# A change to a kernel

A Trainium2 kernel in raw Bass. Each change is traced through the code before it is run; then its result is given, and at the end why.

## The inputs

From the reference program:

~~~python
kernel_name = 'mk_prb_d1_jaxref_r4_80b870'
_drawn_inputs = setup_inputs
def setup_inputs(seed: int=0):
    np.random.seed(seed)
    _w = jnp.asarray
    def _L0_attn_setup():
        import jax, jax.numpy as jnp
        import numpy as np
        HEADS = 32
        key = jax.random.key(seed)
        ks = jax.random.split(key, 5)
        H = 1024
        B, S = (2, 512)
        w_scale = 1.0 / np.sqrt(H)
        return {'x': jax.random.normal(ks[0], (B, S, H), dtype=jnp.float32), 'attn_qkvw': jax.random.normal(ks[1], (H, 3 * H), dtype=jnp.float32) * w_scale, 'attn_qkvb': jax.random.normal(ks[2], (3 * H,), dtype=jnp.float32) * 0.02, 'attn_ow': jax.random.normal(ks[3], (H, H), dtype=jnp.float32) * w_scale, 'attn_ob': jax.random.normal(ks[4], (H,), dtype=jnp.float32) * 0.02}
    _L0_attn_in = _L0_attn_setup()
    def _L0_ffn_setup():
        import jax, jax.numpy as jnp
        import numpy as np
        IN_F = 1024
        OUT_F = 1024
        RANK = 8
        NUM_EXPERTS = 64
        TOP_K = 16
        ROUTER_DIM = 16
        ALPHA = 32
        SCALING = ALPHA / TOP_K
        BOTTLENECK = NUM_EXPERTS * RANK
        key = jax.random.key(seed)
        ks = jax.random.split(key, 5)
        x = jax.random.normal(ks[0], (4, 1024, IN_F), dtype=jnp.float32)
        bound_a = float(np.sqrt(6.0 / IN_F))
        A_w = jax.random.uniform(ks[1], (BOTTLENECK, IN_F), jnp.float32, -bound_a, bound_a)
        B_w = jax.random.normal(ks[2], (OUT_F, BOTTLENECK), dtype=jnp.float32) * 0.02
        Wq_w = jax.random.normal(ks[3], (ROUTER_DIM, IN_F), dtype=jnp.float32) * 0.02
        keys = jax.random.normal(ks[4], (NUM_EXPERTS, ROUTER_DIM), dtype=jnp.float32) * 0.01
        return {'x': x, 'A_w': A_w, 'B_w': B_w, 'Wq_w': Wq_w, 'keys': keys}
    _L0_ffn_in = _L0_ffn_setup()
    _d = {'L0_attn_x': _L0_attn_in['x'], 'L0_attn_attn_qkvw': _L0_attn_in['attn_qkvw'], 'L0_attn_attn_qkvb': _L0_attn_in['attn_qkvb'], 'L0_attn_attn_ow': _L0_attn_in['attn_ow'], 'L0_attn_attn_ob': _L0_attn_in['attn_ob'], 'L0_ffn_A_w': _L0_ffn_in['A_w'], 'L0_ffn_B_w': _L0_ffn_in['B_w'], 'L0_ffn_Wq_w': _L0_ffn_in['Wq_w'], 'L0_ffn_keys': _L0_ffn_in['keys']}
    _x0 = _d['L0_attn_x']
    _d['L0_attn_x'] = jax.random.normal(jax.random.fold_in(jax.random.key(seed), 1), (1, 2048, 1024), dtype=_x0.dtype)
    del _x0
    return _d
def setup_inputs(seed=0):
    import zlib
    import numpy as np
    out = dict(_drawn_inputs(seed))
    spreads = {}
    factors = {'L0_attn_attn_qkvb': 2.833, 'L0_attn_attn_ob': 2.885}
    for name, (base, spread) in spreads.items():
        noise = np.random.default_rng([zlib.crc32(name.encode()), seed]).standard_normal(out[name].shape)
        drawn = base * np.exp(spread * noise) if base else spread * noise
        out[name] = jnp.asarray(drawn.astype(out[name].dtype))
    for name, factor in factors.items():
        out[name] = (out[name] * factor).astype(out[name].dtype)
    return out
~~~

## The kernel

This version passes the check below. Parts that the changes do not touch are left out, as marked.

~~~python
from contextlib import ExitStack
import concourse.bass as bass
from concourse import mybir
F32 = mybir.dt.float32
F32R = mybir.dt.float32r
ALU = mybir.AluOpType
ACT = mybir.ActivationFunctionType
AX_X = mybir.AxisListType.X
P = 128
T = 2048
D = 1024
HEADS = 32
HD = D // HEADS
SCALE = HD ** -0.5
EPS = 1e-5
KT = D // P
TT = T // P
NQ = 512
QB = T // NQ
CHUNK = NQ // P
EXPERTS = 64
RANK = 8
BOTTLENECK = EXPERTS * RANK
ROUTER = 16
# ... lines 25 to 31 left out
WROW = KT * P + 1
WSLOT = (KT * P // HD + 1) * HD
V_TILES = 8
V_GROUPS = (D // NQ) * (TT // V_TILES)
V_STEPS = V_GROUPS * KT
V_SLOTS = 4
PACK = 3 * HD
# ... lines 39 to 43 left out
LAST_POOL_TILES = [1, 2, 4, 5, 7, 8, 10]
LAST_POOL_ORDER = [2, 3, 4, 5, 6, 7, 8, 9, 10]
LAST_ONES_TILES = [11, 12, 13, 14, 15]
LAST = HEADS - 1
SLOTS = 3
RING = 8
LEAD = 4
TRANSPOSED_AT = TT - LEAD + 1
WIDE_FROM = (HEADS - 2, TT - LEAD)
# ... lines 53 to 62 stand in the diff
    eng.wait_ge(sem, value)
def project_inputs(nc, x, wcat, wv, vb, keys_t, qk_scr, v_scr, gate_scr, cz_scr, ehi, elo, stage, qk0, q12, k12, v01,
                   part_max0, z3_stored):
    with ExitStack() as ctx:
        def sb(name, shape, dt=F32):
            return ctx.enter_context(nc.sbuf_tensor(name, shape, dt))
        def sem(name):
            return ctx.enter_context(nc.semaphore(name))
        xhi = sb("xhi", [P, KT, T], F32R)
        xlo = sb("xlo", [P, KT, T], F32R)
        wraw = sb("wraw", [P, 2, WSLOT])
        whi = sb("whi", [P, 2, KT * P], F32R)
        wlo = sb("wlo", [P, 2, KT * P], F32R)
        ident = sb("ident", [P, P])
        keys = sb("keys", [2 * ROUTER, EXPERTS])
        vbias = v01[:, :, :, :].rearrange("p u t c -> p (u t c)")
        stats = sb("stats", [P, CHUNK, 2, 6])
        mv = sb("mv", [P, CHUNK, 2])
        std = sb("std", [P, CHUNK, 2])
# ... lines 82 to 85 left out
        ps = ctx.enter_context(nc.psum_tensor("ps_a", [P, 8, NQ], F32))
# ... lines 87 to 111 left out
        whi_done = sem("whi_done")
        wlo_done = sem("wlo_done")
        mm_ready = sem("mm_ready")
# ... lines 115 to 176 left out
        def _(sp):
            def load_w(blk, slot):
                sp.dma_start(wraw[:, slot, 0:WROW], wcat[bass.ds(blk, 1), :, :].rearrange("a p n -> (a p) n")) \
                    .then_inc(w_loaded[slot], 16)
# ... lines 181 to 184 left out
            def store_qk(blk, u):
                row = (blk - 1) * P
                for part, ev in ((0, ehi), (1, elo)):
                    sp.dma_start(qk_scr[part, bass.ds(row, P), :], ev[:, u, :]).then_inc(stored[u], 16)
# ... lines 189 to 198 left out
            sp.wait_ge(wlo_done, 1)
# ... lines 200 to 280 left out
        def _(pool):
# ... lines 282 to 308 left out
        def _(pe):
            pe.wait_ge(ident_done, 2)
            def transpose_x(n):
# ... lines 312 to 314 left out
                for k in range(KT):
                    last = pe.transpose(ps[:, 4 + 2 * (t % 2) + k // 4, (k % 4) * P:(k % 4 + 1) * P],
                                        xn[:, t, k * P:(k + 1) * P], ident[:, :])
                last.then_inc(xt_ready, 1)
            def router(c):
# ... lines 320 to 322 left out
                for k in range(KT):
                    for xx in (xhi, xlo):
                        last = pe.matmul(ps[0:2 * ROUTER, router_bank(c), :], w_router[:, k, :], xx[:, k, tk],
                                         start=(k == 0 and xx is xhi), stop=(k == KT - 1 and xx is xlo))
                last.then_inc(mm_ready, 1)
            def first_block(c, ks):
# ... lines 329 to 332 left out
                for k in ks:
                    wk = slice(k * P, (k + 1) * P)
                    for i, (w, xx) in enumerate(((whi, xhi), (whi, xlo), (wlo, xhi))):
                        last = pe.matmul(ps[:, c, :], w[:, 1, wk], xx[:, k, tk],
# ... lines 337 to 339 left out
            def project(slot, nb):
                n = 0
                tk = bass.ds(nb * NQ, NQ)
                for k in range(KT):
                    wk = slice(k * P, (k + 1) * P)
                    for w, xx in ((whi, xhi), (whi, xlo), (wlo, xhi)):
                        last = pe.matmul(ps_flat[:, tk], w[:, slot, wk], xx[:, k, tk],
# ... lines 347 to 366 left out
            for t in range(TT):
                last = pe.matmul(ps[:, 6 + t // 8, (t % 8) * EXPERTS:(t % 8 + 1) * EXPERTS],
# ... lines 369 to 372 left out
            for t in range(TT):
                last = pe.transpose(ps[0:EXPERTS, 4 + t // 4, (t % 4) * P:(t % 4 + 1) * P], sc[:, t, :], ident[:, :])
# ... lines 375 to 379 left out
            for n in range(V_STEPS):
                g, k = divmod(n, KT)
                pe.wait_ge(vlo_done, n + 1)
                for j in range(V_TILES):
# ... lines 384 to 388 left out
                    for i, (xx, w) in enumerate(((xhi, whi), (xlo, whi), (xhi, wlo))):
                        last = pe.matmul(ps[:, j, :], xx[:, k, t * P:(t + 1) * P], v_slot(w, n),
# ... lines 391 to 403 left out
            for z in range(Z_BLOCKS):
                blk = Z0 + z
                pe.wait_ge(wlo_done, blk + 1)
                for nb in range(QB):
# ... lines 408 to 413 left out
                    for k in range(KT):
                        wk, tk = slice(k * P, (k + 1) * P), slice(nb * NQ, (nb + 1) * NQ)
                        for w, xx in ((whi, xhi), (whi, xlo), (wlo, xhi)):
                            last = pe.matmul(ps[:, nb, :], w[:, (z + 1) % 2, wk], xx[:, k, tk],
# ... lines 418 to 427 left out
        def _(act):
# ... lines 429 to 436 left out
            def normalise(n):
                t = n % CHUNK
                act.wait_ge(shift_ready, n + 1)
                wait(act, xt_ready, n - CHUNK + 1)
                act.activation(xn[:, t, :], x_in[:, t, :], ACT.Identity, bias=mv[:, t, 0:1], scale=std[:, t, 1:2])                     .then_inc(xn_ready, 1)
# ... lines 442 to 457 left out
            def q_part(u, blk, nb):
                c = slice(nb * NQ, (nb + 1) * NQ)
                act.wait_ge(mm_ready, product(blk, nb))
                act.activation(ehi[:, u, c].bitcast(F32R), ps[:, nb, :], ACT.Identity,
                               bias=wraw[:, (u + 1) % 2, KT * P:WROW]).then_inc(hi_done, 1)
            def round_v(n):
                act.wait_ge(vw_loaded[n % V_SLOTS], 16 * (n // V_SLOTS + 1))
                if n < V_SLOTS:
                    act.wait_ge(mm_ready, product(Z0 - 2 + n // 2, 3))
                else:
                    act.wait_ge(v_ready, v_step(n - V_SLOTS))
                act.activation(v_slot(whi, n), v_slot(wraw, n), ACT.Copy).then_inc(vhi_done, 1)
# ... lines 470 to 500 left out
        def _(dve):
# ... lines 502 to 506 left out
            def variance(n):
# ... lines 508 to 510 left out
                wait(dve, xn_ready, n - CHUNK + 1)
# ... lines 512 to 514 left out
            def shift(n):
                t = n % CHUNK
                dve.wait_ge(std_ready, n + 1)
                dve.reciprocal(std[:, t, 1:2], std[:, t, 0:1]).then_inc(rstd_done, 1)
                dve.wait_ge(rstd_done, n + 1)
                dve.tensor_scalar(mv[:, t, 0:1], mv[:, t, 0:1], std[:, t, 1:2], -1.0, ALU.mult, ALU.mult)                     .then_inc(shift_ready, 1)
            def rest_x(n):
                dve.wait_ge(xhi_done, n + 1)
                tok = slice(n * P, (n + 1) * P)
                dve.tensor_tensor(xlo[:, :, tok], transposed(n % CHUNK), xhi[:, :, tok].bitcast(F32), ALU.subtract)                     .then_inc(xlo_done, 1)
            def router_query(c):
                dve.wait_ge(mm_ready, product(0, c))
                dve.tensor_copy(qr_t[:, c * NQ:(c + 1) * NQ], ps[0:2 * ROUTER, router_bank(c), :]).then_inc(lo_done, 1)
# ... lines 528 to 541 left out
            def rest(u, blk):
                for nb in range(QB):
                    c = slice(nb * NQ, (nb + 1) * NQ)
                    dve.wait_ge(hi_done, hi_count(blk, nb))
                    dve.scalar_tensor_tensor(out=elo[:, u, c].bitcast(F32R), in0=ps[:, nb, :],
                                             scalar=wraw[:, (u + 1) % 2, KT * P:WROW], in1=ehi[:, u, c],
                                             op0=ALU.add, op1=ALU.subtract).then_inc(lo_done, 1)
# ... lines 549 to 587 left out
            dve.tensor_copy(gate_t, ps[0:EXPERTS, 4:8, :].rearrange("p b n -> p (b n)")).then_inc(gate_t_ready, 1)
# ... lines 589 to 593 left out
            for n in range(V_GROUPS * V_TILES):
# ... lines 595 to 598 left out
                dve.tensor_tensor(v_out[:, j, :], ps[:, j, :], vbias[:, half * NQ:(half + 1) * NQ], ALU.add) \
                    .then_inc(v_taken, 1)
            for b in range(Z_BLOCKS):
# ... lines 602 to 604 left out
                for nb in range(QB):
                    for t, n in maxima0(QB * b + nb):
                        dve.wait_ge(max0_ready, QB * t + n + 1)
                        dve.tensor_reduce(part_max0[:, t, n:n + 1], ps[:, bank0(t, n), :], AX_X, ALU.max) \
                            .then_inc(max0_free, 1)
                    if (QB * TT - 1) in (QB * t + n for t, n in maxima0(QB * b + nb)):
                        dve.wait_ge(max0_free, QB * TT)
                        dve.tensor_reduce(row_max0[:, :], part_max0[:, :, :], AX_X, ALU.max).then_inc(rowmax0_ready, 1)
                    if (b, nb) == FLIP0_AT:
                        dve.wait_ge(flip0_ready, 1)
                        dve.tensor_scalar(neg_max0[:, :].bitcast(F32R), ps[0:TT, 4, 0:P], -1.0, None, ALU.mult) \
                            .then_inc(neg0_ready, 1)
                    c = slice(nb * NQ, (nb + 1) * NQ)
# ... lines 618 to 624 stand in the diff
        def sem(name):
# ... lines 626 to 638 stand in the diff
        neg_max = [sb(f"neg_max{s}", [TT, P]) for s in range(2)]
        ident = sb("ident_b", [P, P])
        ps = ctx.enter_context(nc.psum_tensor("ps_b", [P, 8, NQ], F32))
        ST_BANKS, RING_BANKS = 3, 4
        RING_BANK, PV_BANK = 3, 7
        ident_done = sem("b_ident_done")
        ones_done = sem("ones_done")
        kq_loaded = [sem(f"kq_loaded{s}") for s in range(SLOTS)]
        v_loaded = [sem(f"v_loaded{s}") for s in range(SLOTS)]
# ... lines 648 to 650 left out
        pv_done = sem("pv_done")
        pool_done = sem("pool_done")
        cleared = sem("cleared")
        chained = [sem("chained0"), sem("chained1")]
        mx_ready = sem("mx_ready")
        mx_free = sem("mx_free")
# ... lines 657 to 670 stand in the diff
            return 16 * 6 * (h // SLOTS + (1 if h % SLOTS == 2 else 0))
        def v_count(h):
            return 16 * (h // SLOTS + (1 if h % SLOTS == 2 else 0))
        def maxima_at(h, t):
            if h == 0:
                first, count = (6 * (t - 1), 6) if t < 6 else (30 + 5 * (t - 6), 5)
                return [(1 + n // 64, n // QB % TT, n % QB) for n in range(first, first + count)] if t else []
            hn, tn = (h + 1, t + LEAD) if t + LEAD < TT else (h + 2, t + LEAD - TT)
            return [(hn, tn, b) for b in range(QB)] if hn < HEADS else []
        ring_order = []
        for h in range(HEADS):
            for t in range(TT):
                ring_order += [("max", *u) for u in maxima_at(h, t)]
                if t == SUMS_AT and h >= 1:
                    ring_order.append(("sum", h - 1, 0, 0))
                if t == TRANSPOSED_AT and h < LAST:
                    ring_order.append(("flip", h + 1, 0, 0))
        ring_order.append(("sum", LAST, 0, 0))
        ring_place = {u: n for n, u in enumerate(ring_order)}
# ... lines 690 to 693 left out
        def ring_bank(u):
            if u == ("sum", LAST, 0, 0):
                u = ("sum", LAST - 1, 0, 0)
            return RING_BANK + ring_place[u] % RING_BANKS
# ... lines 698 to 711 left out
        def wait_ring(eng, u):
            if u == ("sum", LAST, 0, 0):
                eng.wait_ge(sums_taken, LAST)
# ... lines 715 to 721 left out
            elif kind == "sum":
                eng.wait_ge(sums_taken, h + 1)
# ... lines 724 to 739 left out
        def tile(h, t):
            return psum_q[h % 2] if based(h, t) else probs[slot(h, t)]
# ... lines 742 to 750 left out
        def _(sp):
# ... lines 752 to 769 left out
            def invert_sums(h):
                sp.wait_ge(sums_taken, h + 1)
                for b in range(QB):
                    sp.dma_start(sums_q[b * HD:(b + 1) * HD, :], sums_b[b * HD:b * HD + 1, :]) \
                        .then_inc(sums_spread, 16)
                sp.wait_ge(recip_done, h + 1)
                sp.dma_start(recip_scr.rearrange("(p c) -> p c", p=P), recip_q[:, :]).then_inc(recip_stored, 16)
                sp.wait_ge(recip_stored, 16 * (h + 1))
                for b in range(QB):
                    sp.dma_start(recip_b[b * HD:(b + 1) * HD, :],
                                 recip_scr[b * NQ:(b + 1) * NQ].partition_broadcast(HD)).then_inc(recip_loaded, 16)
            def store_ctx(h):
                for b in range(QB):
                    sp.wait_ge(ctx_ready, h + 1)
                    sp.dma_start(cz_scr[BOTTLENECK + h * HD:BOTTLENECK + (h + 1) * HD, b * NQ:(b + 1) * NQ],
                                 out_ctx[h % 2][b * HD:(b + 1) * HD, :]).then_inc(ctx_stored[h % 2], 16)
            def load_ready_rows():
                for s in range(2):
                    sp.wait_ge(ctx_stored[s], 16 * QB * (4 * (READY_KT - Z_BLOCKS) // 2))
                for u in range(2):
                    sp.dma_start(craw[:, u, 0:READY_KT, :],
                                 cz_scr[0:READY_KT * P, u * P:(u + 1) * P].rearrange("(k p) t -> p k t", p=P)) \
                        .then_inc(ready_loaded[u], 16)
            load_keys(2)
            sp.wait_ge(z3_stored, 16 * QB)
            load_queries(2)
            load_values(2)
            sp.dma_start(w_early[:, :, :], w2[0:EARLY * P, :].rearrange("(k p) n -> p k n", p=P)) \
                .then_inc(early_loaded, 16)
            for h in range(HEADS):
                if h >= 1:
                    sp.wait_ge(pv_done, TT * h)
                    if h + 2 < HEADS:
                        load_keys(h + 2)
                    if h >= 2:
                        store_ctx(h - 2)
                    if h == LAST:
                        load_ready_rows()
                    if h + 2 < HEADS:
                        sp.wait_ge(pv_done, TT * h + 4)
                        load_queries(h + 2)
                    invert_sums(h - 1)
                    if h + 2 < HEADS:
# ... lines 813 to 824 stand in the diff
            pool.wait_ge(ident_done, 1)
            pool.affine_select(out=ident[:, :], in_=ident[:, :], compare_op=ALU.not_equal, fill=1.0,
                               base=0, pattern=[[-1, P]], channel_multiplier=1).then_inc(ident_done, 1)
# ... lines 828 to 832 left out
            def add(h, t):
                n = pool_tiles(h).index(t)
                acc = psum_p[h % 2]
                if n == 1:
                    wait(pool, sum_ready, h - 1)
# ... lines 838 to 840 left out
                first = acc if n > 1 else tile(h, pool_tiles(h)[0])
                pool.tensor_tensor(acc[:, :], first[:, :], tile(h, t)[:, :], ALU.add).then_inc(pool_done, 1)
            def normalise(h):
# ... lines 844 to 851 stand in the diff
                wait(pool, chained[h % 2], chain_count(h, t) - 16)
                pool.wait_ge(exp_done, 64 * h + 4 * t + 4)
                pool.sem_inc(cleared, 1)
                pool.dma_start(psum_q[h % 2][:, :], tile(h, t)[:, :], accum_op=ALU.add) \
                    .then_inc(chained[h % 2], 16)
            for h in range(HEADS):
# ... lines 858 to 869 stand in the diff
                n = 64 * h + 4 * t + b
                s = h % SLOTS
                if before_in_bank[n] is not None:
# ... lines 873 to 875 left out
                pe.matmul(ps[:, st_bank(n), :], kp[s][0:PACK + 1, t * P:(t + 1) * P],
                          qp[s][0:PACK + 1, b * NQ:(b + 1) * NQ], start=True, stop=True).then_inc(st_ready, 1)
            def scores(hn, tn, b):
# ... lines 879 to 881 left out
                if tn == 0 and b == 0:
                    wait(pe, kq_loaded[s], kq_count(hn))
                pe.matmul(ps[:, ring_bank(u), :], qp[s][0:PACK, tn * P:(tn + 1) * P],
                          kp[s][0:PACK, b * NQ:(b + 1) * NQ], start=True, stop=True).then_inc(mx_ready, 1)
            def transpose_max(h):
# ... lines 887 to 891 left out
                pe.transpose(ps[0:TT, ring_bank(u), 0:P], row_max[h % 2][:, :], ident[:, :]).then_inc(mx_ready, 1)
            def values(h, t):
                pe.wait_ge(exp_done, 64 * h + 4 * t + 4)
                if t == 0:
                    wait(pe, v_loaded[h % SLOTS], v_count(h))
                    wait(pe, raw_done, h)
                for b in range(QB):
                    last = pe.matmul(ps[b * HD:(b + 1) * HD, PV_BANK, :], vh[h % SLOTS][:, t, :],
                                     tile(h, t)[:, b * NQ:(b + 1) * NQ], start=(t == 0), stop=(t == TT - 1))
                last.then_inc(pv_done, 1)
            def sum_of(bank, data, start, stop):
                for b in range(QB):
                    last = pe.matmul(ps[b * HD:(b + 1) * HD, bank, :], ones[:, :], data[:, b * NQ:(b + 1) * NQ],
                                     start=start, stop=stop)
                return last
            def sums(h):
# ... lines 908 to 912 left out
                sum_of(ring_bank(u), psum_p[h % 2], False, True).then_inc(sum_ready, 1)
# ... lines 914 to 950 left out
            bank = ring_bank(("sum", LAST, 0, 0))
            pe.wait_ge(chained[LAST % 2], chain_count(LAST, LAST_CHAIN_TILES[-1]))
            sum_of(bank, psum_q[LAST % 2], False, False)
            pe.wait_ge(pool_done, pool_count(LAST, LAST_POOL_TILES[-1]))
            sum_of(bank, psum_p[LAST % 2], False, True).then_inc(sum_ready, 1)
        @block.scalar
        def _(act):
            def take_raw(h):
                act.wait_ge(pv_done, TT * (h + 1))
                wait(act, ctx_ready, h - 2)
                act.activation(raw_ctx[h % 3][:, :], ps[:, PV_BANK, :], ACT.Copy).then_inc(raw_done, 1)
            def take_sums(h):
                act.wait_ge(sum_ready, h + 1)
                wait(act, sums_spread, 16 * QB * h)
                act.activation(sums_b[:, :], ps[:, ring_bank(("sum", h, 0, 0)), :], ACT.Copy).then_inc(sums_taken, 1)
            def wait_tile(h, t):
                if based(h, t):
                    wait(act, sum_ready, h - 1)
# ... lines 969 to 972 left out
                act.wait_ge(pv_done, TT * hp + tp + 1)
# ... lines 974 to 977 left out
            for h in range(HEADS):
                for t in range(TT):
                    wait_tile(h, t)
                    for b in range(QB):
                        n = 64 * h + 4 * t + b
                        act.wait_ge(st_ready, n + 1)
                        act.activation(tile(h, t)[:, b * NQ:(b + 1) * NQ], ps[:, st_bank(n), :],
                                       ACT.Exp, scale=SCALE).then_inc(exp_done, 1)
                    if t == 0 and h >= 1:
# ... lines 987 to 994 stand in the diff
                u = ("max", hn, tn, b)
                dve.wait_ge(mx_ready, ready_count(u))
                dve.tensor_reduce(part_max[hn % 2][:, tn, b:b + 1], ps[:, ring_bank(u), :], AX_X, ALU.max) \
                    .then_inc(mx_free, 1)
            def take_transposed(h):
# ... lines 1000 to 1003 left out
                dve.tensor_scalar(neg_max[h % 2][:, :].bitcast(F32R), ps[0:TT, ring_bank(u), 0:P], -1.0, None,
                                  ALU.mult).then_inc(neg_ready, 1)
            def reciprocal(h):
                dve.wait_ge(sums_spread, 16 * QB * (h + 1))
                wait(dve, recip_stored, 16 * h)
                dve.reciprocal(recip_q[:, :], sums_q[:, :]).then_inc(recip_done, 1)
            def row_maxima(h):
                dve.wait_ge(mx_free, 64 * h)
                dve.tensor_reduce(row_max[h % 2][:, :], part_max[h % 2][:, :, :], AX_X, ALU.max) \
                    .then_inc(rowmax_ready, 1)
            for h in range(HEADS):
# ... lines 1015 to 1042 stand in the diff
        chi_done = sem("chi_done")
        clo_done = sem("clo_done")
        xb_done = sem("xb_done")
        mm_ready = sem("c_mm_ready")
        res_ready = sem("res_ready")
        out_stored = [sem("out_stored0"), sem("out_stored1")]
        last_recip = sem("last_recip")
        last_recip_stored = sem("last_recip_stored")
# ... lines 1051 to 1059 stand in the diff
            return part, sum(len(PIECES[v]) - 1 for v in range(u)) + piece + 1
        def raw_w(k):
# ... lines 1062 to 1068 stand in the diff
        def _(sp):
            def load(i, u):
                tok = bass.ds((2 * i + u) * P, P)
                sp.dma_start(craw[:, u, :, :], cz_scr[:, tok].rearrange("(k p) t -> p k t", p=P)) \
                    .then_inc(c_loaded[u], 16)
# ... lines 1074 to 1094 stand in the diff
                    .then_inc(c_loaded[u], 16)
            sp.dma_start(ob[:, :], bias.partition_broadcast(P)).then_inc(ob_loaded, 16)
            for u in range(2):
                sp.dma_start(xt[:, u, :], x[u * P:(u + 1) * P, :]).then_inc(x_loaded[u], 16)
            with sp.Fori(0, TT // 2 - 1) as i:
                for u in range(2):
                    n = 2 * i + u + 1
                    sp.wait_ge(clo_done, n)
                    sp.wait_ge(res_ready, n)
                    load(i + 1, u)
                    sp.dma_start(out[bass.ds((2 * i + u) * P, P), :], res[:, u, :]).then_inc(out_stored[u], 16)
            for u in range(2):
                n = TT - 1 + u
                sp.wait_ge(res_ready, n)
                sp.dma_start(out[(n - 1) * P:n * P, :], res[:, u, :]).then_inc(out_stored[u], 16)
            for u in range(2):
# ... lines 1111 to 1119 stand in the diff
                    pool.wait_ge(x_loaded[u], 16 * (i + 1))
# ... lines 1121 to 1149 stand in the diff
        @block.scalar
        def _(act):
            def split(i, u):
                act.wait_ge(c_loaded[u], 16 * (i + 1))
                wait(act, mm_ready, 2 * i + u - 1)
                act.activation(chi[:, u, :, :], craw[:, u, :, :], ACT.Copy).then_inc(chi_done, 1)
            def split_piece(u, piece):
                k0, k1 = PIECES[u][piece]
                act.wait_ge(ready_loaded[u] if k1 <= READY_KT else c_loaded[u], 16)
                act.activation(chi[:, u, k0:k1, :], craw[:, u, k0:k1, :], ACT.Copy) \
                    .then_inc(piece_done(u, piece, chi_part, chi_done)[0], 1)
# ... lines 1161 to 1172 stand in the diff
            with act.Fori(1, TT // 2) as i:
                for u in range(2):
                    split(i, u)
        @block.vector
        def _(dve):
            def split(i, u):
                dve.wait_ge(chi_done, 2 * i + u + 1)
                dve.tensor_tensor(clo[:, u, :, :], craw[:, u, :, :], chi[:, u, :, :].bitcast(F32), ALU.subtract) \
                    .then_inc(clo_done, 1)
            def split_piece(u, piece):
                k0, k1 = PIECES[u][piece]
                dve.wait_ge(*piece_done(u, piece, chi_part, chi_done))
                dve.tensor_tensor(clo[:, u, k0:k1, :], craw[:, u, k0:k1, :], chi[:, u, k0:k1, :].bitcast(F32),
                                  ALU.subtract).then_inc(piece_done(u, piece, clo_part, clo_done)[0], 1)
            def split_w(k):
                dve.wait_ge(whi_done, k + 1)
                dve.tensor_tensor(wlo[:, k, :], raw_w(k), whi[:, k, :].bitcast(F32), ALU.subtract) \
                    .then_inc(wlo_done, 1)
            def finish(i, u):
# ... lines 1192 to 1208 stand in the diff
                finish(0, u)
                split(1, u)
            with dve.Fori(1, TT // 2 - 1) as i:
# ... lines 1212 to 1216 left out
def build(nc, x, wcat, wv, vb, keys_t, w2, bias, out):
    qk_scr = nc.dram_tensor("qk_scr", [2, 2 * D, T], F32, kind="Internal").ap()
    v_scr = nc.dram_tensor("v_scr", [T, D], F32, kind="Internal").ap()
    gate_scr = nc.dram_tensor("gate_scr", [EXPERTS, T], F32, kind="Internal").ap()
    recip_scr = nc.dram_tensor("recip_scr", [T], F32, kind="Internal").ap()
    cz_scr = nc.dram_tensor("cz_scr", [D + BOTTLENECK, T], F32, kind="Internal").ap()
    with ExitStack() as ctx:
        ctx.enter_context(nc.sbuf_tensor("lead_in", [P, HD], F32))
        with nc.sbuf_tensor("ehi", [P, 2, T], F32) as ehi:
            pass
        qk0 = ctx.enter_context(nc.sbuf_tensor("qk0", [P, 2, T], F32R))
# ... lines 1228 to 1241 stand in the diff
        part_max0 = ctx.enter_context(nc.sbuf_tensor("part_max0", [P, TT, QB], F32))
        project_inputs(nc, x, wcat, wv, vb, keys_t, qk_scr, v_scr, gate_scr, cz_scr, ehi, elo, stage, qk0, q12, k12, v01,
                       part_max0, z3_stored)
        w_early = ctx.enter_context(nc.sbuf_tensor("w2_early", [P, EARLY, D], F32))
        early_loaded = ctx.enter_context(nc.semaphore("early_loaded"))
        craw = ctx.enter_context(nc.sbuf_tensor("craw", [P, 2, OUT_KT, P], F32))
        ready_loaded = [ctx.enter_context(nc.semaphore(f"ready_loaded{u}")) for u in range(2)]
# ... lines 1249 to 1259 stand in the diff
    from concourse.bass_utils import run_bass_kernel_spmd
    x = np.ascontiguousarray(inputs["L0_attn_x"]).reshape(T, D)
    qkvw = np.asarray(inputs["L0_attn_attn_qkvw"])
    qkvb = np.asarray(inputs["L0_attn_attn_qkvb"])
    router = np.zeros((D, P), np.float32)
    router[:, :ROUTER] = np.asarray(inputs["L0_ffn_Wq_w"]).T
    cols = np.concatenate([router, qkvw[:, :2 * D], np.asarray(inputs["L0_ffn_A_w"]).T], axis=1)
    wcat = np.zeros((BLOCKS, P, WROW), np.float32)
    wcat[:, :, :KT * P] = cols.reshape(KT, P, BLOCKS, P).transpose(2, 1, 0, 3).reshape(BLOCKS, P, KT * P)
    wcat[1:Z0, :, KT * P] = qkvb[:2 * D].reshape(Z0 - 1, P)
    arrays = {
        "x": x,
        "wcat": wcat,
        "wv": np.ascontiguousarray(qkvw[:, 2 * D:]),
        "vb": np.ascontiguousarray(qkvb[2 * D:]),
        "keys_t": np.tile(np.asarray(inputs["L0_ffn_keys"]).T, (2, 1)),
        "w2": np.concatenate([np.asarray(inputs["L0_ffn_B_w"]).T, np.asarray(inputs["L0_attn_attn_ow"])], axis=0),
        "bias": np.ascontiguousarray(inputs["L0_attn_attn_ob"]),
# ... lines 1278 to 1284 left out
~~~

## The check

Each version is built for the chip and then run in the instruction-level simulator with its race detector on. The run must end, and the outputs must be finite and agree with the reference within bounds. A version can fail by a data race, a semaphore race, a deadlock, NaN or inf, wrong values, a read of memory that it has not written, or a refusal by the build. The simulator fills memory that was never written with NaN and refuses most reads of bytes that still belong to an earlier tile.

## Change 1, to the kernel above

~~~diff
--- before.py
+++ after.py
@@ -53,10 +53,13 @@
 SUMS_AT, RECIPROCAL_AT = 6, 9
 OUT_KT = KT + Z_BLOCKS
 READY_KT = OUT_KT - 1
-FIRST_KT = 4
+FIRST_KT = 6
 ROUND_LAG = 3
 FLIP0_AT = (Z_BLOCKS - 1, 1)
-EARLY = 6
+EARLY = 7
+SPLIT_W = 2
+SPLIT_AT = SUMS_AT
+PIECES = {0: [(0, FIRST_KT), (FIRST_KT, READY_KT), (READY_KT, OUT_KT)], 1: [(0, READY_KT), (READY_KT, OUT_KT)]}
 def wait(eng, sem, value):
     if isinstance(value, int) and value <= 0:
         return
@@ -618,7 +621,7 @@
                     dve.wait_ge(mm_ready, quarter(blk, nb))
                     dve.tensor_tensor(elo[:, u, c], ps[:, nb, :], gates[:, u, c], ALU.mult).then_inc(lo_done, 1)
 def attend(nc, qk_scr, v_scr, recip_scr, cz_scr, w2, w_early, early_loaded, qk0, q12, k12, v01, part_max0,
-           z3_stored, craw, ready_loaded, tail):
+           z3_stored, craw, ready_loaded, tail, w2_split, chi, clo, split_done, seam):
     with ExitStack() as ctx:
         def sb(name, shape, dt=F32):
             return ctx.enter_context(nc.sbuf_tensor(name, shape, dt))
@@ -626,13 +629,18 @@
             return ctx.enter_context(nc.semaphore(name))
         kp = [qk0[:, 1, :], k12[:, 0, :], k12[:, 1, :]]
         qp = [qk0[:, 0, :], q12[:, 0, :], q12[:, 1, :]]
-        vh = [v01[:, 0, :, :], v01[:, 1, :, :], sb("vh2", [P, TT, HD])]
-        probs = [sb(f"probs{s}", [P, T]) for s in range(RING)]
-        psum_p = [sb(f"psum_p{s}", [P, T]) for s in range(2)]
-        psum_q = [sb(f"psum_q{s}", [P, T]) for s in range(2)]
-        raw_last, sums_b, recip_b, sums_q, recip_q, last_spread = tail
+        whi, wlo = w2_split
+        psum_p, psum_q, probs = [], [], []
+        for n_tiles in (OUT_KT // 2 - 1, RING - OUT_KT // 2 + 1):
+            (psum_p if not psum_p else psum_q).append(sb(f"psum_{len(probs)}", [P, T]))
+            for _ in range(n_tiles):
+                probs.append(sb(f"probs{len(probs)}", [P, T]))
+        psum_p.append(sb("psum_p1", [P, T]))
+        psum_q.append(sb("psum_q1", [P, T]))
+        raw_last, sums_b, recip_b, sums_q, recip_q, out_last = tail
         raw_ctx = [raw_last if s == LAST % 3 else sb(f"raw_ctx{s}", [P, NQ]) for s in range(3)]
         out_ctx = [sb(f"out_ctx{s}", [P, NQ]) for s in range(2)]
+        vh = [v01[:, 0, :, :], v01[:, 1, :, :], sb("vh2", [P, TT, HD])]
         ones = sb("ones", [P, HD])
         part_max = [part_max0, sb("part_max1", [P, TT, QB])]
         row_max = [sb(f"row_max{s}", [P, TT]) for s in range(2)]
@@ -657,14 +665,12 @@
         rowmax_ready = sem("rowmax_ready")
         neg_ready = sem("neg_ready")
         raw_done = sem("raw_done")
-        sum_ready = sem("sum_ready")
+        sum_ready, sums_spread, ctx_ready, ctx_stored = seam
+        whi_done, wlo_done, chi_part, clo_part = split_done
         sums_taken = sem("sums_taken")
-        sums_spread = sem("sums_spread")
         recip_done = sem("recip_done")
         recip_stored = sem("recip_stored")
         recip_loaded = sem("recip_loaded")
-        ctx_ready = sem("ctx_ready")
-        ctx_stored = [sem("ctx_stored0"), sem("ctx_stored1")]
         def loads(h):
             return h // SLOTS + (1 if h % SLOTS else 0)
         def kq_count(h):
@@ -813,12 +819,6 @@
                         load_values(h + 2)
                 if h < LAST:
                     load_negmax(h + 1)
-            store_ctx(LAST - 1)
-            for s in range(2):
-                sp.wait_ge(ctx_stored[s], 16 * QB * (HEADS // 2 - (LAST % 2 == s)))
-            sp.wait_ge(sums_taken, HEADS)
-            for b in range(QB):
-                sp.dma_start(sums_q[b * HD:(b + 1) * HD, :], sums_b[b * HD:b * HD + 1, :]).then_inc(last_spread, 16)
         @block.gpsimd
         def _(pool):
             pool.memset(ident[:, :], 0.0).then_inc(ident_done, 1)
@@ -844,8 +844,8 @@
                 pool.wait_ge(raw_done, h + 1)
                 pool.wait_ge(recip_loaded, 16 * QB * (h + 1))
                 wait(pool, ctx_stored[h % 2], 16 * QB * (h // 2))
-                pool.tensor_tensor(out_ctx[h % 2][:, :], raw_ctx[h % 3][:, :], recip_b[:, :], ALU.mult) \
-                    .then_inc(ctx_ready, 1)
+                out = out_last if h == LAST - 1 else out_ctx[h % 2][:, :]
+                pool.tensor_tensor(out, raw_ctx[h % 3][:, :], recip_b[:, :], ALU.mult).then_inc(ctx_ready, 1)
             def chain(h, t):
                 if t == chain_tiles(h)[0]:
                     pool.wait_ge(pv_done, TT * h + BASE_TILE + 1)
@@ -858,12 +858,11 @@
                 if h >= 2:
                     normalise(h - 2)
                 for t in LAST_POOL_ORDER if h == LAST else POOL_ORDER:
-                    if h == LAST and t == LAST_POOL_TILES[-1]:
-                        normalise(LAST - 1)
                     if t in chain_tiles(h):
                         chain(h, t)
                     else:
                         add(h, t)
+            normalise(LAST - 1)
         @block.tensor
         def _(pe):
             def scores_t(h, t, b):
@@ -987,8 +986,16 @@
                         take_raw(h - 1)
                     if t == SUMS_AT and h >= 1:
                         take_sums(h - 1)
+                    if h == LAST and t == SPLIT_AT:
+                        act.wait_ge(ready_loaded[0], 16)
+                        act.wait_ge(pv_done, TT * (LAST - 1))
+                        act.activation(chi[:, 0, 0:FIRST_KT, :], craw[:, 0, 0:FIRST_KT, :], ACT.Copy).then_inc(chi_part, 1)
+                    if h == LAST and t - SPLIT_AT - 1 in range(SPLIT_W):
+                        k = t - SPLIT_AT - 1
+                        act.wait_ge(early_loaded, 16)
+                        act.wait_ge(sum_ready, LAST)
+                        act.activation(whi[:, k, :], w_early[:, k, :], ACT.Copy).then_inc(whi_done, 1)
             take_raw(LAST)
-            take_sums(LAST)
         @block.vector
         def _(dve):
             def take_max(hn, tn, b):
@@ -1015,28 +1022,37 @@
                 for t in range(TT):
                     for u in maxima_at(h, t):
                         take_max(*u)
+                    if h == LAST and t == RECIPROCAL_AT:
+                        dve.wait_ge(chi_part, 1)
+                        dve.tensor_tensor(clo[:, 0, 0:FIRST_KT, :], craw[:, 0, 0:FIRST_KT, :],
+                                          chi[:, 0, 0:FIRST_KT, :].bitcast(F32), ALU.subtract).then_inc(clo_part, 1)
+                        for k in range(SPLIT_W):
+                            dve.wait_ge(whi_done, k + 1)
+                            dve.tensor_tensor(wlo[:, k, :], w_early[:, k, :], whi[:, k, :].bitcast(F32), ALU.subtract) \
+                                .then_inc(wlo_done, 1)
                     if t == RECIPROCAL_AT and h >= 1:
                         reciprocal(h - 1)
                     if (h + 1, TT - 1, QB - 1) in maxima_at(h, t):
                         row_maxima(h + 1)
                     if t == TRANSPOSED_AT and h < LAST:
                         take_transposed(h + 1)
-def project_output(nc, x, w2, bias, cz_scr, w_early, early_loaded, ehi, chi, clo, ob, w_last, v01, recip_scr, craw,
-                   ready_loaded, tail, out):
+    return ring_bank(("sum", LAST, 0, 0))
+def project_output(nc, x, w2, bias, cz_scr, w_early, early_loaded, ehi, chi, clo, ob, w_mid, w_last, recip_scr, craw,
+                   ready_loaded, tail, w2_split, split_done, seam, sum_bank, out):
     with ExitStack() as ctx:
         def sb(name, shape, dt=F32):
             return ctx.enter_context(nc.sbuf_tensor(name, shape, dt))
         def sem(name):
             return ctx.enter_context(nc.semaphore(name))
-        whi = sb("w2hi", [P, OUT_KT, D], F32R)
-        wlo = sb("w2lo", [P, OUT_KT, D], F32R)
+        whi, wlo = w2_split
+        sb("w2_place", [P, 2 * OUT_KT * D])
         w_late = sb("w2_late", [P, OUT_KT - EARLY - 2, D])
-        raw_last, sums_b, recip_b, sums_q, recip_q, last_spread = tail
+        raw_last, sums_b, recip_b, sums_q, recip_q, out_last = tail
+        sum_ready, sums_spread, ctx_ready, ctx_stored = seam
+        whi_done, wlo_done, chi_part, clo_part = split_done
         xt, res = (ehi[:, i, :].rearrange("p (u d) -> p u d", u=2) for i in range(2))
         ps = ctx.enter_context(nc.psum_tensor("ps_c", [P, 8, NQ], F32))
         w_loaded = [sem(f"w2_loaded{k}") for k in range(EARLY, OUT_KT)]
-        whi_done = sem("w2hi_done")
-        wlo_done = sem("w2lo_done")
         c_loaded = [sem("c_loaded0"), sem("c_loaded1")]
         x_loaded = [sem("xc_loaded0"), sem("xc_loaded1")]
         ob_loaded = sem("ob_loaded")
@@ -1051,9 +1067,11 @@
         last_recip_loaded = sem("last_recip_loaded")
         last_ready = sem("last_ready")
         last_stored = sem("last_stored")
-        PIECES = {0: [(0, FIRST_KT), (FIRST_KT, READY_KT), (READY_KT, OUT_KT)], 1: [(0, READY_KT), (READY_KT, OUT_KT)]}
-        chi_part = sem("chi_part")
-        clo_part = sem("clo_part")
+        last_taken = sem("last_taken")
+        last_spread = sem("last_spread")
+        first_bank = [0, 4 if sum_bank == 3 else 2]
+        def banks(u):
+            return slice(first_bank[u], first_bank[u] + 2)
         def piece_done(u, piece, part, whole):
             if piece == len(PIECES[u]) - 1:
                 return whole, u + 1
@@ -1062,7 +1080,7 @@
             if k < EARLY:
                 return w_early[:, k, :]
             if k >= OUT_KT - 2:
-                return w_last[:, :] if k == OUT_KT - 1 else v01[:, :, :, :].rearrange("p u t c -> p (u t c)")
+                return w_last[:, :] if k == OUT_KT - 1 else w_mid[:, :]
             return w_late[:, k - EARLY, :]
         block = ctx.enter_context(nc.Block())
         @block.sync
@@ -1074,21 +1092,29 @@
                 sp.dma_start(xt[:, u, :], x[tok, :]).then_inc(x_loaded[u], 16)
             def load_w(k):
                 sp.dma_start(raw_w(k), w2[k * P:(k + 1) * P, :]).then_inc(w_loaded[k - EARLY], 16)
-            for k in range(EARLY, EARLY + 3):
+            for k in range(EARLY, EARLY + 2):
                 load_w(k)
+            sp.wait_ge(last_taken, 1)
+            for b in range(QB):
+                sp.dma_start(sums_q[b * HD:(b + 1) * HD, :], sums_b[b * HD:b * HD + 1, :]).then_inc(last_spread, 16)
+            for k in range(EARLY + 2, OUT_KT):
+                load_w(k)
+            sp.wait_ge(ctx_ready, LAST)
+            for b in range(QB):
+                sp.dma_start(cz_scr[BOTTLENECK + (LAST - 1) * HD:BOTTLENECK + LAST * HD, b * NQ:(b + 1) * NQ],
+                             out_last[b * HD:(b + 1) * HD, :]).then_inc(ctx_stored[(LAST - 1) % 2], 16)
             sp.wait_ge(last_recip, 1)
             sp.dma_start(recip_scr.rearrange("(p c) -> p c", p=P), recip_q[:, :]).then_inc(last_recip_stored, 16)
-            load_w(EARLY + 3)
             sp.wait_ge(last_recip_stored, 16)
             for b in range(QB):
                 sp.dma_start(recip_b[b * HD:(b + 1) * HD, :],
                              recip_scr[b * NQ:(b + 1) * NQ].partition_broadcast(HD)).then_inc(last_recip_loaded, 16)
-            for k in range(EARLY + 4, OUT_KT):
-                load_w(k)
             sp.wait_ge(last_ready, 1)
             for b in range(QB):
                 sp.dma_start(cz_scr[BOTTLENECK + LAST * HD:BOTTLENECK + HEADS * HD, b * NQ:(b + 1) * NQ],
                              sums_b[b * HD:(b + 1) * HD, :]).then_inc(last_stored, 16)
+            for s in range(2):
+                sp.wait_ge(ctx_stored[s], 16 * QB * (HEADS // 2 - (LAST % 2 == s)))
             sp.wait_ge(last_stored, 16 * QB)
             for u in range(2):
                 sp.dma_start(craw[:, u, READY_KT, :], cz_scr[READY_KT * P:OUT_KT * P, u * P:(u + 1) * P]) \
@@ -1111,9 +1137,6 @@
                 sp.wait_ge(out_stored[u], 16 * TT // 2)
         @block.gpsimd
         def _(pool):
-            pool.wait_ge(last_recip_loaded, 16 * QB)
-            pool.tensor_tensor(sums_b[:, :], raw_last[:, :], recip_b[:, :], ALU.mult).then_inc(last_ready, 1)
-            pool.wait_ge(last_ready, 1)
             pool.wait_ge(ob_loaded, 16)
             with pool.Fori(0, TT // 2) as i:
                 for u in range(2):
@@ -1121,29 +1144,34 @@
                     pool.tensor_tensor(xt[:, u, :], xt[:, u, :], ob[:, :], ALU.add).then_inc(xb_done, 1)
         @block.tensor
         def _(pe):
-            def tile(i, u, first=False):
-                if not first:
-                    pe.wait_ge(chi_done, 2 * i + u + 1)
-                    pe.wait_ge(clo_done, 2 * i + u + 1)
-                wait(pe, res_ready, 2 * i + u - 1)
-                n = 0
-                for k in range(OUT_KT):
-                    if first:
+            def products(u, k):
+                for n, (c, w) in enumerate(((chi, whi), (chi, wlo), (clo, whi))):
+                    for b in range(2):
+                        last = pe.matmul(ps[:, first_bank[u] + b, :], c[:, u, k, :], w[:, k, b * NQ:(b + 1) * NQ],
+                                         start=(k == 0 and n == 0), stop=(k == OUT_KT - 1 and n == 2))
+                return last
+            def first_tiles(ks):
+                for u in range(2):
+                    for k in ks:
                         for n_piece, (k0, k1) in enumerate(PIECES[u]):
                             if k == k0:
                                 pe.wait_ge(*piece_done(u, n_piece, chi_part, chi_done))
                                 pe.wait_ge(*piece_done(u, n_piece, clo_part, clo_done))
-                    if first and u == 0:
-                        pe.wait_ge(whi_done, k + 1)
-                        pe.wait_ge(wlo_done, k + 1)
-                    for c, w in ((chi, whi), (chi, wlo), (clo, whi)):
-                        for b in range(2):
-                            last = pe.matmul(ps[:, 2 * u + b, :], c[:, u, k, :], w[:, k, b * NQ:(b + 1) * NQ],
-                                             start=(n == 0), stop=(n == 3 * OUT_KT - 1))
-                        n += 1
+                        if u == 0:
+                            pe.wait_ge(whi_done, k + 1)
+                            pe.wait_ge(wlo_done, k + 1)
+                        last = products(u, k)
+                    if k == OUT_KT - 1:
+                        last.then_inc(mm_ready, 1)
+            def tile(i, u):
+                pe.wait_ge(chi_done, 2 * i + u + 1)
+                pe.wait_ge(clo_done, 2 * i + u + 1)
+                wait(pe, res_ready, 2 * i + u - 1)
+                for k in range(OUT_KT):
+                    last = products(u, k)
                 last.then_inc(mm_ready, 1)
-            tile(0, 0, True)
-            tile(0, 1, True)
+            first_tiles(range(READY_KT))
+            first_tiles(range(READY_KT, OUT_KT))
             with pe.Fori(1, TT // 2) as i:
                 for u in range(2):
                     tile(i, u)
@@ -1161,12 +1189,13 @@
             def split_w(k):
                 act.wait_ge(early_loaded if k < EARLY else w_loaded[k - EARLY], 16)
                 act.activation(whi[:, k, :], raw_w(k), ACT.Copy).then_inc(whi_done, 1)
-            split_piece(0, 0)
-            split_w(0)
-            split_w(1)
-            split_piece(0, 1)
-            for k in range(2, OUT_KT):
+            act.wait_ge(sum_ready, HEADS)
+            act.wait_ge(sums_spread, 16 * QB * LAST)
+            act.activation(sums_b[:, :], ps[:, sum_bank, :], ACT.Copy).then_inc(last_taken, 1)
+            for k in range(SPLIT_W, OUT_KT):
                 split_w(k)
+                if k == FIRST_KT - 2:
+                    split_piece(0, 1)
             split_piece(1, 0)
             split_piece(0, 2)
             split_piece(1, 1)
@@ -1192,17 +1221,20 @@
                 dve.wait_ge(mm_ready, 2 * i + u + 1)
                 dve.wait_ge(xb_done, 2 * i + u + 1)
                 wait(dve, out_stored[u], 16 * i)
-                dve.tensor_tensor(res[:, u, :], ps[:, 2 * u:2 * u + 2, :].rearrange("p b n -> p (b n)"),
+                if isinstance(i, int) and i == 0:
+                    dve.wait_ge(ctx_stored[(LAST - 1) % 2], 16 * QB * HEADS // 2)
+                dve.tensor_tensor(res[:, u, :], ps[:, banks(u), :].rearrange("p b n -> p (b n)"),
                                   xt[:, u, :], ALU.add).then_inc(res_ready, 1)
-            split_piece(0, 0)
-            split_w(0)
-            dve.wait_ge(last_spread, 16 * QB)
-            dve.reciprocal(recip_q[:, :], sums_q[:, :]).then_inc(last_recip, 1)
-            split_w(1)
-            split_piece(0, 1)
-            for k in range(2, OUT_KT):
+            for k in range(SPLIT_W, OUT_KT):
                 split_w(k)
+                if k == FIRST_KT - 2:
+                    split_piece(0, 1)
+                if k == FIRST_KT:
+                    dve.wait_ge(last_spread, 16 * QB)
+                    dve.reciprocal(recip_q[:, :], sums_q[:, :]).then_inc(last_recip, 1)
             split_piece(1, 0)
+            dve.wait_ge(last_recip_loaded, 16 * QB)
+            dve.tensor_tensor(sums_b[:, :], raw_last[:, :], recip_b[:, :], ALU.mult).then_inc(last_ready, 1)
             split_piece(0, 2)
             split_piece(1, 1)
             for u in range(2):
@@ -1228,14 +1260,14 @@
         with nc.sbuf_tensor("elo", [P, 2, T], F32) as elo:
             pass
         with ExitStack() as reuse:
+            ob = reuse.enter_context(nc.sbuf_tensor("ob", [P, D], F32))
+            w_last = reuse.enter_context(nc.sbuf_tensor("w2_last", [P, D], F32))
             chi = reuse.enter_context(nc.sbuf_tensor("chi", [P, 2, OUT_KT, P], F32R))
-            ob = reuse.enter_context(nc.sbuf_tensor("ob", [P, D], F32))
+            w_mid = reuse.enter_context(nc.sbuf_tensor("w2_mid", [P, D], F32))
+            clo = reuse.enter_context(nc.sbuf_tensor("clo", [P, 2, OUT_KT, P], F32R))
         q12 = ctx.enter_context(nc.sbuf_tensor("q12", [P, 2, T], F32R))
         with nc.sbuf_tensor("stage", [P, 2 * T], F32) as stage:
             pass
-        with ExitStack() as reuse:
-            clo = reuse.enter_context(nc.sbuf_tensor("clo", [P, 2, OUT_KT, P], F32R))
-            w_last = reuse.enter_context(nc.sbuf_tensor("w2_last", [P, D], F32))
         k12 = ctx.enter_context(nc.sbuf_tensor("k12", [P, 2, T], F32R))
         v01 = ctx.enter_context(nc.sbuf_tensor("v01", [P, 2, TT, HD], F32))
         z3_stored = ctx.enter_context(nc.semaphore("z3_stored"))
@@ -1249,11 +1281,16 @@
         tail = [ctx.enter_context(nc.sbuf_tensor(n, [P, w], F32))
                 for n, w in (("raw_last", NQ), ("sums_b", NQ), ("recip_b", NQ), ("sums_q", HD), ("recip_q", HD))]
         tail[-2:] = [q[:, 0:T // P] for q in tail[-2:]]
-        tail.append(ctx.enter_context(nc.semaphore("last_spread")))
-        attend(nc, qk_scr, v_scr, recip_scr, cz_scr, w2, w_early, early_loaded, qk0, q12, k12, v01, part_max0,
-               z3_stored, craw, ready_loaded, tail)
-        project_output(nc, x, w2, bias, cz_scr, w_early, early_loaded, ehi, chi, clo, ob, w_last, v01, recip_scr, craw,
-                       ready_loaded, tail, out)
+        tail.append(ehi[:, 1, 0:NQ])
+        with ExitStack() as reuse:
+            w2_split = [reuse.enter_context(nc.sbuf_tensor(n, [P, OUT_KT, D], F32R)) for n in ("w2hi", "w2lo")]
+        split_done = [ctx.enter_context(nc.semaphore(n)) for n in ("w2hi_done", "w2lo_done", "chi_part", "clo_part")]
+        seam = [ctx.enter_context(nc.semaphore(n)) for n in ("sum_ready", "sums_spread", "ctx_ready")]
+        seam.append([ctx.enter_context(nc.semaphore(f"ctx_stored{s}")) for s in range(2)])
+        bank = attend(nc, qk_scr, v_scr, recip_scr, cz_scr, w2, w_early, early_loaded, qk0, q12, k12, v01, part_max0,
+                      z3_stored, craw, ready_loaded, tail, w2_split, chi, clo, split_done, seam)
+        project_output(nc, x, w2, bias, cz_scr, w_early, early_loaded, ehi, chi, clo, ob, w_mid, w_last, recip_scr, craw,
+                       ready_loaded, tail, w2_split, split_done, seam, bank, out)
 def kernel(**inputs):
     import numpy as np
     import concourse.bacc as bacc
~~~

### Trace

1. Hunks in order.
- Constants: `FIRST_KT` 4→6, `EARLY` 6→7, new `SPLIT_W`, `SPLIT_AT`, global `PIECES`.
- `attend` buffers: `psum_p`, `psum_q` and `probs` interleaved; `vh2` moved after `out_ctx`; `out_last` added.
- `attend` semaphores: `sum_ready`, `sums_spread`, `ctx_ready`, `ctx_stored` passed in.
- SP tail of `attend` removed: `store_ctx(LAST - 1)`, both `ctx_stored` waits, the last spread.
- Pool: `normalise(LAST - 1)` moved after its loop, writing `out_last`.
- ACT and DVE in head 31: first pieces of `chi`/`clo`, and `whi`/`wlo` 0 and 1.
- `project_output`: `w2_place`, smaller `w_late`, `w_mid`, `banks(u)`, reordered SP loads, last-head product moved to DVE, PE split into `first_tiles`.
- `build`: `ob`, `w_last`, `chi`, `w_mid`, `clo` laid over `q12`, `k12`, `v01`; `w2_split` laid over what follows `tail`.

2. Space. `OUT_KT` is 8 + 4 = 12. In bytes before `attend`: lead_in 128, `qk0` 16384, `q12` 16384, `k12` 16384, `v01` 4096, `part_max0` 256, `w_early` 28672, `craw` 12288, tail 3·2048 + 2·128 = 6400. Sum 100992. `attend` adds 12 tiles of 8192 = 98304, `raw_ctx` 4096, `out_ctx` 4096, `vh2` 2048, ones 128, `part_max1` 256, `row_max` 128, `neg_max` 1024, ident 512: 110592. The total is 211584 against about 208 KiB. `project_output` adds 98304 + 12288 = 110592, the same total. Both fit.

3. Does the early `chi`/`clo` hit live heads? The overlay, in KiB from `q12`: `ob` 0–4, `w_last` 4–8, `chi` 8–20, `w_mid` 20–24, `clo` 24–36. `q12[:,1]` is 8–16 and `k12[:,1]` is 24–32, slot 2, whose last head is 29. `chi[:,0,0:6]` is 8–11 and `clo[:,0,0:6]` is 24–27. ACT has `act.wait_ge(pv_done, TT * (LAST - 1))` = 480, which is heads 0 to 29 finished, and DVE waits on `chi_part`. Closed.

4. Early `whi`/`wlo`. `whi` starts at the first 8 KiB tile, `psum_p[0]`; five probs follow, so `wlo` at 48 KiB starts at `psum_q[0]`. Slices 0 and 1 together are exactly one tile, in `whi` and in `wlo`. Head 31 uses index 1; index 0 was head 30's, read by its sum. `act.wait_ge(sum_ready, LAST)` = 31 covers sums 0 to 30. The body of `sums(h)` is partly left out, but its final increment is on the accumulating `psum_p` product. DVE follows through `whi_done`.

5. Can head 31 deadlock? ACT at t=6 waits for `ready_loaded[0]`. SP reaches `load_ready_rows` after `pv_done` 496 and `store_ctx(29)`, which needs Pool's `normalise(29)` at the start of head 31. None of that needs ACT beyond t=0. DVE at t=9 needs ACT's t=7 and t=8, which need no DVE work of head 31 since `maxima_at(31, t)` is empty. `reciprocal(30)` comes afterwards, and Pool needs it only for `normalise(30)` after its loop. No cycle.

6. `out_last` is `ehi[:,1,0:NQ]`, inside `kp[0]`, head 30's keys. Pool waits for `raw_done` 31, set after `pv_done` 496, so those reads are over. Later `res[:,0]` covers it; `finish(0, u)` waits for `ctx_stored[0]` at 1024 = 16 even heads × 64. Closed.

7. PSUM banks. The last sum is in a bank from 3 to 6. u=0 writes 0 and 1; u=1 writes 2,3, or 4,5 when the sum bank is 3. ACT's copy of the sum bank therefore meets no new matmul. Each bank gets `start` only at k=0, n=0.

8. Counts in the last phase. `chi_part`: 1 in `attend`, 2 from piece (0,1), 3 from (1,0); `piece_done` asks 1, 2, 3. `whi_done` runs 1..12. `last_spread` precedes the `sums_b` overwrite; `ctx_ready` 31 precedes the `recip_b` overwrite. SP issues all weights before waiting for `last_recip`, so ACT and DVE reach it.

9. Next, the first loads of `project_output`. `w_late` begins 98304 bytes after `tail`, where `attend` began `raw_ctx`. There `raw_ctx[0]` and `raw_ctx[2]` fill bytes 0–4095 (index 1 is `raw_last`), `out_ctx[0]` 4096–6143 and `out_ctx[1]` 6144–8191. `raw_w(7)` is `w_late[:,0]`, 0–4095; `raw_w(8)` is `w_late[:,1]`, 4096–8191. So `for k in range(EARLY, EARLY + 2): load_w(k)` overwrites both `raw_ctx` tiles and both `out_ctx` tiles with no preceding wait in that block.

10. Who still reads `out_ctx[1]`? At h=31 SP issues `store_ctx(29)`: four DMAs from `out_ctx[1]`, taking `ctx_stored[1]` from 896 to 960. Which wait asks for 960? `load_ready_rows` asks 16·4·14 = 896. `normalise(29)` asked for 896. `normalise(30)` asks for `ctx_stored[0]` at 960, the other semaphore. The old SP tail asked for 960 on s=1; that block is removed. Its replacement stands after `last_ready`, behind `load_w(8)`. No printed wait on `ctx_stored[1]` orders the store's reads before the load's writes.

11. Does another order close it? SP later waits for `recip_stored` and others, which belong to different DMAs. The Trainium skill's DMA page says two DMAs through the same engine or queue are not ordered and that the ordering available is the completion semaphore. It does describe the increment as landing after earlier writes of that SDMA engine, yet also says completion is not FIFO per issuing engine. An engine barrier at the block's end would not itself show that an issued DMA has finished. The kernel guards such a case across a block: `sp.wait_ge(z3_stored, 16 * QB)` stands before `load_queries(2)`, which overwrites staging memory from the previous block.

12. `load_w(7)` over `raw_ctx[0]`: `normalise(30)` reads it at Pool's end. Formerly SP waited for that result in `store_ctx(30)`; now only the block boundary orders the two. A barrier there would close this one.

13. Remaining: `load_w(9)` over `vh2`, ones and small tiles follows `last_taken`; `w_mid` and `w_last` over head 31's keys and queries do too. These close.

14. Forecast: space, deadlock, counts and values hold. The deciding fault is likely the pair of `store_ctx(29)` reading `out_ctx[1]` and `load_w(8)` writing it, a data race for the detector. What remains uncertain is whether later completions on SP's queue, or the block end, are credited as ordering.

Verdict before the run: it fails with a data race (chance of passing: 27 in 100).

### Result

The version read memory that it had not written, or went out of bounds.

~~~text
RuntimeError: Attempt to read data for psum tensor ps_c (id: 3) accessed memory that's potentially conflicting with
  - ps_b (line 649, 
~~~

## Trying a fix

The cut message names `ps_c` as the tensor read and `ps_b` as the conflicting one; 649 is the line of the failing version that allocates `ps_b`. `attend` leaves head 31's sum in `ps_b`. The change moved its copy into `project_output`, where `act.activation(sums_b[:, :], ps[:, sum_bank, :], ACT.Copy)` reads through `ps_c`, a new tensor over the same banks that has written nothing there. The bank number crosses the seam, the tensor does not. One PSUM tensor has to live through both blocks; allocating it in `build` keeps the late copy and avoids an expired handle. The other carried SBUF data keep their handles. The seam also lost a completion wait: 960 on `ctx_stored[1]` before the loads, for step 10's `out_ctx[1]` store; that is restored.

~~~diff
--- before.py
+++ after.py
@@ -622,5 +622,5 @@
                     dve.tensor_tensor(elo[:, u, c], ps[:, nb, :], gates[:, u, c], ALU.mult).then_inc(lo_done, 1)
 def attend(nc, qk_scr, v_scr, recip_scr, cz_scr, w2, w_early, early_loaded, qk0, q12, k12, v01, part_max0,
-           z3_stored, craw, ready_loaded, tail, w2_split, chi, clo, split_done, seam):
+           z3_stored, craw, ready_loaded, tail, w2_split, chi, clo, split_done, seam, ps):
     with ExitStack() as ctx:
         def sb(name, shape, dt=F32):
@@ -647,5 +647,4 @@
         neg_max = [sb(f"neg_max{s}", [TT, P]) for s in range(2)]
         ident = sb("ident_b", [P, P])
-        ps = ctx.enter_context(nc.psum_tensor("ps_b", [P, 8, NQ], F32))
         ST_BANKS, RING_BANKS = 3, 4
         RING_BANK, PV_BANK = 3, 7
@@ -1039,5 +1038,5 @@
     return ring_bank(("sum", LAST, 0, 0))
 def project_output(nc, x, w2, bias, cz_scr, w_early, early_loaded, ehi, chi, clo, ob, w_mid, w_last, recip_scr, craw,
-                   ready_loaded, tail, w2_split, split_done, seam, sum_bank, out):
+                   ready_loaded, tail, w2_split, split_done, seam, ps, sum_bank, out):
     with ExitStack() as ctx:
         def sb(name, shape, dt=F32):
@@ -1052,5 +1051,4 @@
         whi_done, wlo_done, chi_part, clo_part = split_done
         xt, res = (ehi[:, i, :].rearrange("p (u d) -> p u d", u=2) for i in range(2))
-        ps = ctx.enter_context(nc.psum_tensor("ps_c", [P, 8, NQ], F32))
         w_loaded = [sem(f"w2_loaded{k}") for k in range(EARLY, OUT_KT)]
         c_loaded = [sem("c_loaded0"), sem("c_loaded1")]
@@ -1093,4 +1091,5 @@
             def load_w(k):
                 sp.dma_start(raw_w(k), w2[k * P:(k + 1) * P, :]).then_inc(w_loaded[k - EARLY], 16)
+            sp.wait_ge(ctx_stored[LAST % 2], 16 * QB * (HEADS // 2 - 1))
             for k in range(EARLY, EARLY + 2):
                 load_w(k)
@@ -1288,8 +1287,9 @@
         seam = [ctx.enter_context(nc.semaphore(n)) for n in ("sum_ready", "sums_spread", "ctx_ready")]
         seam.append([ctx.enter_context(nc.semaphore(f"ctx_stored{s}")) for s in range(2)])
+        ps = ctx.enter_context(nc.psum_tensor("ps_b", [P, 8, NQ], F32))
         bank = attend(nc, qk_scr, v_scr, recip_scr, cz_scr, w2, w_early, early_loaded, qk0, q12, k12, v01, part_max0,
-                      z3_stored, craw, ready_loaded, tail, w2_split, chi, clo, split_done, seam)
+                      z3_stored, craw, ready_loaded, tail, w2_split, chi, clo, split_done, seam, ps)
         project_output(nc, x, w2, bias, cz_scr, w_early, early_loaded, ehi, chi, clo, ob, w_mid, w_last, recip_scr, craw,
-                       ready_loaded, tail, w2_split, split_done, seam, bank, out)
+                       ready_loaded, tail, w2_split, split_done, seam, ps, bank, out)
 def kernel(**inputs):
     import numpy as np
~~~

The sum is now written and read through one tensor, so the conflict has no second owner. PSUM space stays at eight banks, and `first_bank` still keeps the new products off the sum's bank. The restored wait asks for 15 odd heads times 64, or 960, all issued by SP earlier, so it cannot deadlock. The remaining risk is a later race at the seam that the aborted run hid; a pass is more likely than not. Chance of passing: 77 in 100.

The patched version passed the check.

The run confirms that one tensor across the seam satisfies the ownership check; the patched version was not run on a chip. The hunks that carry `ps` across the seam leave addresses and instructions alike and only quiet the check. The restored wait is an addition: only `load_w(8)` overwrites `out_ctx[1]`, so it needlessly holds `load_w(7)` too. "has to live through both blocks" is too strong: a read inside `attend` would also do, undoing the late copy.

## Why change 1 failed

The deciding rule comes from the stated check: the simulator refuses most reads of bytes that still belong to an earlier tile, this ACT copy among them, and `act.wait_ge(sum_ready, HEADS)` gives order, not ownership. Before the change, `take_sums(LAST)` read the bank inside `attend`. Only the checker objects to this read: on a chip `sum_bank` is the same bank, and the Trainium skill's PSUM page says data persists, even across kernels in one process. The failing version was not run on a chip.

The trace in hindsight. What step 7 states holds, but it stopped too soon. It examined the copy from `sum_bank` only for collisions with new matmuls, and never asked under which name the bank had been written. The new `return ring_bank(("sum", LAST, 0, 0))` showed a value handed over by number alone, with the check's text stating the refusal.

Steps 9 to 11 and 14 forecast a race between `store_ctx(29)` reading `out_ctx[1]` and `load_w(8)`. The failing run stopped at the refused read, and the patched version has a wait for that store, so neither run confirms or refutes the pair. Step 11 left out that within one ring a later packet's write comes after an earlier packet's read. That order alone does not reach across DMA engines, over which the store and the load may be spread.

Step 14 was wrong that this pair is the deciding fault of the run, and its "values hold" did not cover the seam read.

To carry over. When a change moves the read of an on-chip result, here in PSUM, past the end of the scope that allocated it, check that the read goes through the tensor that last wrote those bytes; a matching address or bank number and a semaphore do not satisfy this checker.
